# A change to a kernel

A Trainium2 kernel in raw Bass. Each change is traced through the code before it is run; then its result is given, and at the end why.

## The inputs

From the reference program:

~~~python
kernel_name = 'mk_xattn_ffn_d4_seqx_r4_09db22'
~~~

The reference program's inputs, by name, type and shape:

~~~text
x: float32 [4, 512, 256]
ctx_1024: float32 [4, 64, 256]
L0_xattn_Wq: float32 [256, 256]
L0_xattn_bq: float32 [256]
L0_xattn_Wkv: float32 [256, 512]
L0_xattn_bkv: float32 [512]
L0_xattn_Wo: float32 [256, 256]
L0_xattn_bo: float32 [256]
L0_ffn_router_w: float32 [256, 8]
L0_ffn_gate_proj: float32 [8, 256, 704]
L0_ffn_up_proj: float32 [8, 256, 704]
L0_ffn_down_proj: float32 [8, 704, 256]
L1_xattn_fm_w: float32 [16, 16]
L1_xattn_fm_b: float32 [16]
L1_xattn_fc_w: float32 [256, 512]
L1_xattn_fc_b: float32 [256]
L1_ffn_w_ln1: float32 [256]
L1_ffn_w_ln2: float32 [256]
L1_ffn_W_kvd: float32 [256, 64]
L1_ffn_W_qd: float32 [256, 64]
L1_ffn_W_ku: float32 [64, 128]
L1_ffn_W_qu: float32 [64, 128]
L1_ffn_W_vu: float32 [64, 256]
L1_ffn_W_ropeq: float32 [64, 128]
L1_ffn_W_ropek: float32 [256, 128]
L1_ffn_W_o: float32 [256, 256]
L1_ffn_Wg_s: float32 [256, 256]
L1_ffn_Wu_s: float32 [256, 256]
L1_ffn_Wd_s: float32 [256, 256]
L1_ffn_Wg_r: float32 [7, 256, 256]
L1_ffn_Wu_r: float32 [7, 256, 256]
L1_ffn_Wd_r: float32 [7, 256, 256]
L1_ffn_W_router: float32 [256, 7]
L1_ffn_routing_bias: float32 [7]
L2_ffn_w_gate: float32 [704, 256]
L2_ffn_w_up: float32 [704, 256]
L2_ffn_w_down: float32 [256, 704]
L3_xattn_w_q: float32 [256, 256]
L3_xattn_b_q: float32 [256]
L3_xattn_w_k: float32 [256, 256]
L3_xattn_b_k: float32 [256]
L3_xattn_w_v: float32 [256, 256]
L3_xattn_b_v: float32 [256]
L3_xattn_w_o: float32 [256, 256]
L3_xattn_b_o: float32 [256]
L3_ffn_Wg: float32 [256, 8]
L3_ffn_W1: float32 [8, 256, 512]
L3_ffn_W2: float32 [8, 256, 512]
L3_ffn_W3: float32 [8, 512, 256]
~~~

## The kernel

This version passes the check below. Parts that the changes do not touch are left out, as marked.

~~~python
from contextlib import ExitStack
import numpy as np
import concourse.bass as bass
from concourse import mybir
ALU = mybir.AluOpType
ACT = mybir.ActivationFunctionType
F32 = mybir.dt.float32
BF16 = mybir.dt.bfloat16
I32 = mybir.dt.int32
U32 = mybir.dt.uint32
AX_X = mybir.AxisListType.X
P = 128
B, S, D = 4, 512, 256
T = B * S // P
TB = S // P
KC = D // P
L = 64
H, HD = 16, 16
HC = H // KC
SCALE = HD ** -0.5
LAT = 64
HH = HD // 2
NE = 8
TOP = 2
# ... lines 25 to 31 left out
def _constants():
    p = np.arange(P)
    parts = {
# ... lines 35 to 61 left out
def within(n, count):
    return n if isinstance(n, int) else n.with_bounds(min_val=0, max_val=count - 1)
# ... lines 64 to 83 left out
def build(nc, ctx, ins, out):
    def sb(name, shape, dt=F32):
        return ctx.enter_context(nc.sbuf_tensor(name, shape, dt))
    consts = sb("consts", [P, ins["consts"].shape[1]])
    def const(k):
        return consts[:, CONST[k][0]:CONST[k][1]]
# ... lines 90 to 92 left out
    xn = sb("xn", [P, T, D])
# ... lines 94 to 118 left out
    def rows(name, n_in, n_out):
# ... lines 120 to 149 left out
    with ExitStack() as st:
        sem = Semaphores(nc, st, "p")
# ... lines 152 to 155 left out
        with nc.Block() as block:
            n_first = 5 + len(loads)
            @block.sync
            def _(sp):
                sp.dma_start(consts[:], ins["consts"]).then_inc(loaded, 16)
                sp.dma_start(x[:], ins["x"].rearrange("b (t p) d -> p (b t) d", p=P)).then_inc(loaded, 16)
                sp.dma_start(ctx_load[:], ins["ctx_1024"].rearrange("b l d -> (b l) d")
                             .rearrange("(k p) d -> p k d", p=P)).then_inc(loaded, 16)
                sp.dma_start(ctx_tok[:], ins["ctx_1024"].rearrange("b l d -> l b d")).then_inc(loaded, 16)
                sp.dma_start(w.fmb_row[:], ins["L1_xattn_fm_b"].partition_broadcast(P)).then_inc(loaded, 16)
                for dst, src in loads:
                    sp.dma_start(dst, src).then_inc(loaded, 16)
            @block.gpsimd
            def _(pool):
                pool.wait_ge(zeroed, 1)
                for h in range(HC):
                    pool.dma_start(w.fm[h * HD:(h + 1) * HD, h * HD:(h + 1) * HD],
                                   ins["L1_xattn_fm_wT"]).then_inc(diag, 16)
                    pool.dma_start(w.fmb[h * HD:(h + 1) * HD, :],
                                   ins["L1_xattn_fm_b"].rearrange("(p a) -> p a", a=1)).then_inc(diag, 16)
                pool.wait_ge(diag, 32 * HC)
            @block.vector
            def _(dve):
                nc.vector.memset(w.fm[:], 0.0).then_inc(zeroed, 1)
                dve.wait_ge(loaded, 16 * n_first)
                nc.vector.tensor_copy(ident_h[:], ident).then_inc(prep, 1)
                nc.vector.tensor_copy(causal_h[:], const("causal")).then_inc(prep, 1)
                nc.vector.tensor_copy(before_h[:], const("before")).then_inc(prep, 1)
                nc.vector.tensor_copy(ones_h[:], ones).then_inc(prep, 1)
                dve.wait_ge(diag, 32 * HC)
                nc.vector.tensor_scalar(w.fmb_neg[:], w.fmb[:], -1.0, None, ALU.mult).then_inc(prep, 1)
                dve.wait_ge(tr_done, 1)
                nc.vector.tensor_copy(ctxT[:].rearrange("p k b l -> p k (b l)"), tp[:]).then_inc(prep, 1)
                for k in range(KC):
                    nc.vector.tensor_copy(ctxT2[:, k], bcast(tp[:, k, :].rearrange("p (b l) -> p b l", b=B), 2, 2))\
                        .then_inc(prep, 1)
            @block.tensor
            def _(pe):
                pe.wait_ge(loaded, 16 * n_first)
                for t in range(B * L // P):
                    for k in range(KC):
                        last = nc.tensor.transpose(tp[:, k, t * P:(t + 1) * P], ctx_load[:, t, k * P:(k + 1) * P], ident)
                last.then_inc(tr_done, 1)
    def normalise(tag, x, xn, rms_weight=None, router=None, stats=None, stats_of_xn=None):
        with ExitStack() as st:
            sem = Semaphores(nc, st, tag)
            tmp = lambda n, s: st.enter_context(nc.sbuf_tensor(f"{tag}_{n}", s, F32))
            stats_done, step, rooted, xn_ready, turned, copied = (sem(n) for n in (
# ... lines 204 to 208 left out
            with nc.Block() as block:
                @block.vector
                def _(dve):
# ... lines 212 to 216 left out
                    nc.vector.tensor_tensor(dif[:], st6[:, :, 1], st6[:, :, 4], ALU.subtract).then_inc(step, 1)
                    nc.vector.tensor_tensor(m2[:], st6[:, :, 2], st6[:, :, 5], ALU.add).then_inc(step, 1)
                    dve.wait_ge(step, 3)
                    nc.vector.tensor_scalar(mean[:], mean[:], 0.5, None, ALU.mult).then_inc(step, 1)
                    nc.vector.tensor_tensor(dif[:], dif[:], dif[:], ALU.mult).then_inc(step, 1)
                    dve.wait_ge(step, 5)
                    nc.vector.tensor_scalar(dif[:], dif[:], 0.25, None, ALU.mult).then_inc(step, 1)
                    dve.wait_ge(step, 6)
                    nc.vector.scalar_tensor_tensor(var[:], m2[:], 1.0 / D, dif[:], ALU.mult, ALU.add).then_inc(step, 1)
# ... lines 226 to 228 left out
                    else:
                        nc.vector.tensor_tensor(dif[:], mean[:], mean[:], ALU.mult).then_inc(step, 1)
# ... lines 231 to 238 left out
                    for t in range(T):
                        if rms_weight is None:
                            nc.vector.tensor_scalar(xn[:, t, :], x[:, t, :], mean[:, t:t + 1], rstd[:, t:t + 1],
                                                    ALU.subtract, ALU.mult).then_inc(xn_ready, 1)
                        else:
                            nc.vector.scalar_tensor_tensor(xn[:, t, :], x[:, t, :], rstd[:, t:t + 1], rms_weight,
                                                           ALU.mult, ALU.mult).then_inc(xn_ready, 1)
# ... lines 246 to 252 left out
                def _(act):
                    act.preload_act_table(ACT.Sqrt)
                    act.wait_ge(step, 8 if rms_weight is None else 9)
                    nc.scalar.activation(root[:], var[:], ACT.Sqrt).then_inc(rooted, 1)
                    for t in range(T if stats_of_xn is None else 0):
                        act.wait_ge(turned, t + 1)
                        nc.scalar.copy(xnT[:, :, t * P:(t + 1) * P], tp[t % 4][:]).then_inc(copied, 1)
# ... lines 260 to 279 left out
    def cross_attention(tag, wq, wk, wv, wo, bq, bk, bv, bo, features=False):
        SG = 2 if features else 1
        VD = HD * SG
        OC = H * VD // P
        PAIRS = H // 2
        with ExitStack() as st:
            sem = Semaphores(nc, st, tag)
            tmp = lambda n, s: st.enter_context(nc.sbuf_tensor(f"{tag}_{n}", s, F32))
            ps = lambda n, s: st.enter_context(nc.psum_tensor(f"{tag}_{n}", s, F32))
            kd = tmp("kd", [P, B, SG, KC, HC, L])
            vd = tmp("vd", [P, B, PAIRS, 2, VD])
            sc = [ps(f"sc{j}", [P, KC, HC * L]) for j in range(2)]
# ... lines 292 to 294 left out
            tmp_p = lambda n, s: prep.enter_context(nc.sbuf_tensor(f"{tag}_{n}", s, F32))
            kT, vt, vz = tmp_p("kT", [P, SG, KC, B, L]), tmp_p("vt", [P, B, H, VD]), tmp_p("vz", [P, B, D])
            k_made, k_done, k_spread, v_made, v_done, v_exp, v_spread = (sem(n) for n in (
                "kmade", "kdone", "kspread", "vmade", "vdone", "vexp", "vspread"))
            with nc.Block() as block:
# ... lines 300 to 321 left out
                def _(act):
                    if features:
                        act.wait_ge(k_made, 1)
                        for s in range(SG):
                            nc.scalar.activation(kT[:, s].rearrange("p c b l -> p c (b l)"), qb[:], ACT.Exp,
                                                 bias=(w.fmb, w.fmb_neg)[s][:, 0:1], scale=(1.0, -1.0)[s])\
                                .then_inc(k_done, 1)
                        for b in range(B):
                            act.wait_ge(v_done, b + 1)
                            for s in range(SG):
                                nc.scalar.activation(vt[:, b, :, s * HD:(s + 1) * HD],
                                                     vz[:, b, :].rearrange("p (h d) -> p h d", d=HD), ACT.Exp,
                                                     scale=(1.0, -1.0)[s]).then_inc(v_exp, 1)
                @block.gpsimd
                def _(pool):
                    nc.gpsimd.tensor_tensor(x[:], x[:], bcast(bo[:], 1, T), ALU.add)
                @block.vector
                def _(dve):
                    if not features:
                        dve.wait_ge(k_made, 1)
                        for c in range(KC):
                            nc.vector.tensor_scalar(kT[:, 0, c].rearrange("p b l -> p (b l)"), qb[:, c, :],
                                                    bk[:, c:c + 1], SCALE, ALU.add, ALU.mult).then_inc(k_done, 1)
# ... lines 345 to 354 left out
                    dve.wait_ge(k_done, KC)
                    for b in range(B):
                        for s in range(SG):
                            for c in range(KC):
                                key = bcast(kT[:, s, c, b, :], 1, HC)
                                mask = bcast(const("head8"), 2, L)
                                nc.vector.tensor_tensor(kd[:, b, s, c], key, mask, ALU.mult).then_inc(k_spread, 1)
                    if features:
                        dve.wait_ge(k_spread, B * SG * KC)
                        nc.vector.tensor_scalar(kd[:].rearrange("p b s c h l -> p (b s c h l)"),
                                                kd[:].rearrange("p b s c h l -> p (b s c h l)"), D ** -0.5, None,
                                                ALU.mult).then_inc(k_spread, 1)
                        dve.wait_ge(v_exp, SG * B)
                    else:
                        dve.wait_ge(v_done, B)
# ... lines 370 to 374 left out
            qT = tmp("qT", [P, SG, KC, 2 * P])
# ... lines 376 to 379 left out
            q_made, q_done, sc_made, max_done, less_done, exp_done, sum_done, rec_done, pt_made, pt_half, o_made, \
                o_done, ot_made, ot_done, y_made, added = (sem(n) for n in (
                    "q", "qd", "sc", "max", "less", "exp", "sum", "rec", "pt", "ptd", "o", "od", "ot", "otd", "y", "added"))
            PAIR = T // 2
            with nc.Block() as block:
                @block.tensor
                def _(pe):
                    def queries(i):
                        for c in range(KC):
                            if features:
                                last = nc.tensor.matmul(qb[:, c, :], w.fm[:], xnT[:, c, bass.ts(i, 2 * P)], start=True, stop=True)
                            else:
                                for k in range(KC):
                                    last = nc.tensor.matmul(qb[:, c, :], wq[:, k, c * P:(c + 1) * P],
                                                            xnT[:, k, bass.ts(i, 2 * P)], start=(k == 0), stop=(k == KC - 1))
                        last.then_inc(q_made, 1)
                    def scores(i, j, b):
                        pe.wait_ge(q_done, (i + 1) * SG * KC)
# ... lines 398 to 402 left out
                        last.then_inc(sc_made, 1)
# ... lines 404 to 409 left out
                    def turn_probs(t, j):
                        pe.wait_ge(exp_done, t + 1)
# ... lines 412 to 423 left out
                    def values(t, j, b):
# ... lines 425 to 429 left out
                        last.then_inc(o_made, 1)
# ... lines 431 to 447 left out
                    queries(0)
                    scores(0, 0, 0)
                    body(0, first=True)
                    with pe.Fori(1, PAIR - 1) as i:
# ... lines 452 to 456 left out
                def _(act):
                    def queries(i):
                        act.wait_ge(q_made, i + 1)
                        for c in range(KC):
                            for s in range(SG):
                                nc.scalar.activation(qT[:, s, c, :], qb[:, c, :], ACT.Exp if features else ACT.Identity,
                                                     bias=(w.fmb, w.fmb_neg)[s][:, 0:1] if features else bq[:, c:c + 1],
                                                     scale=(1.0, -1.0)[s]).then_inc(q_done, 1)
                    def exponentials(t, j):
                        act.wait_ge(less_done, t + 1)
                        nc.scalar.activation(pr[j][:], pr[j][:], ACT.Exp).then_inc(exp_done, 1)
                    def copy_outputs(t, j):
                        act.wait_ge(ot_made, t + 1)
                        nc.scalar.copy(hoT[:].rearrange("p c q -> p (c q)"), ob[j][:]).then_inc(ot_done, 1)
                    def copy_probs(t, j):
                        for half in range(2):
                            act.wait_ge(pt_made, t * 2 + half + 1)
                            nc.scalar.copy(pT[:, 4 * half:4 * half + 4, :].rearrange("p r q -> p (r q)"), sc[j][:, half, :])\
                                .then_inc(pt_half, 1)
                    def body(i, first=False, last_pair=False):
# ... lines 477 to 480 left out
                        if not last_pair:
                            queries(i + 1)
# ... lines 483 to 488 left out
                    queries(0)
                    exponentials(0, 0)
                    body(0, first=True)
                    with act.Fori(1, PAIR - 1) as i:
# ... lines 493 to 496 left out
                def _(dve):
                    def less_maximum(t, j):
                        s3 = sc[j][:].rearrange("p c (h l) -> p (c h) l", l=L)
                        dve.wait_ge(sc_made, t + 1)
                        nc.vector.tensor_reduce(mx[:], s3, AX_X, ALU.max).then_inc(max_done, 1)
                        dve.wait_ge(max_done, t + 1)
                        nc.vector.tensor_tensor(pr[j][:], s3, bcast(mx[:], 2, L), ALU.subtract).then_inc(less_done, 1)
                    def sums(t, j):
                        dve.wait_ge(exp_done, t + 1)
                        nc.vector.tensor_reduce(sm[:], pr[j][:], AX_X, ALU.add).then_inc(sum_done, 1)
                        dve.wait_ge(sum_done, t + 1)
                        nc.vector.reciprocal(rs[j][:], sm[:]).then_inc(rec_done, 1)
                    def divide(t, j):
                        dve.wait_ge(rec_done, t + 1)
                        dve.wait_ge(o_made, t + 1)
                        nc.vector.tensor_tensor(ho[:], ob[j][:].rearrange("p (h d) -> p h d", d=VD),
                                                bcast(rs[j][:], 2, VD), ALU.mult).then_inc(o_done, 1)
# ... lines 514 to 519 left out
                    def body(i, first=False, last_pair=False):
                        t = i * 2
                        if not first:
                            divide(t - 1, 1)
# ... lines 524 to 526 left out
                        if not first:
                            add(t - 1)
                        divide(t, 0)
                        if not first:
                            statistics(t - 1)
                        sums(t + 1, 1)
                        if not last_pair:
                            less_maximum(t + 2, 0)
                        add(t)
                    less_maximum(0, 0)
                    body(0, first=True)
                    with dve.Fori(1, PAIR - 1) as i:
                        body(i)
                    body(PAIR - 1, last_pair=True)
                    divide(T - 1, 1)
                    statistics(T - 2)
# ... lines 543 to 555 stand in the diff
                @block.gpsimd
                def _(pool):
                    for t in (qa, qr, ka, kx, kr):
                        nc.gpsimd.memset(t[:], 0.0).then_inc(laid, 1)
                    nc.gpsimd.memset(va[:], 1.0).then_inc(laid, 1)
                @block.vector
                def _(dve):
                    heads = lambda m: m.rearrange("p (c h d) -> p c h d", c=KC, d=HH)
                    dve.wait_ge(laid, 6)
                    nc.vector.tensor_copy(qa[:, :, :, 0:HH], heads(w.qu[:]))
                    nc.vector.tensor_copy(qa[:, :, :, HH:HD], heads(w.ropeq[:]))
                    nc.vector.tensor_copy(ka[:, :, :, 0:HH], heads(w.ku[:]))
                    q = HH // 2
                    nc.vector.tensor_scalar(qr[:, :, :, HH:HH + q], heads(w.ropeq[:])[:, :, :, q:HH], -1.0, None, ALU.mult)
                    nc.vector.tensor_copy(qr[:, :, :, HH + q:HD], heads(w.ropeq[:])[:, :, :, 0:q])
                    for k in range(KC):
                        rk = heads(w.ropek[:, k, :])
                        nc.vector.tensor_copy(kx[:, k, :, :, HH:HD], rk)
                        nc.vector.tensor_scalar(kr[:, k, :, :, HH:HH + q], rk[:, :, :, q:HH], -1.0, None, ALU.mult)
                        nc.vector.tensor_copy(kr[:, k, :, :, HH + q:HD], rk[:, :, :, 0:q])
            with ExitStack() as s2:
                sem2 = Semaphores(nc, s2, f"{tag}p")
# ... lines 578 to 585 stand in the diff
                lat_made, lat_done, ka_made, kr_made, qa_made, qr_made, cos_k, sin_k, cos_q, sin_q, k_done, q_done, \
                    v_made, v_done = (sem2(n) for n in ("lat", "latd", "ka", "kr", "qa", "qr", "ck", "sk", "cq", "sq",
                                                        "k", "q", "v", "vd"))
                with nc.Block() as block:
                    @block.tensor
                    def _(pe):
                        for bank_read in (cos_k, sin_k, cos_q, sin_q, v_done):
                            pe.sem_inc(bank_read, 1)
                        with pe.Fori(0, B) as b:
                            tokens = lambda k: xnT[:, k, bass.ts(b, S)]
                            for n, wd in ((0, w.kvd), (1, w.qd)):
                                for k in range(KC):
                                    last = nc.tensor.matmul(lp[n][:], wd[:, k, :], tokens(k), start=(k == 0),
                                                            stop=(k == KC - 1))
                                last.then_inc(lat_made, 1)
                            pe.wait_ge(lat_done, b * 2 + 2)
                            for c in range(KC):
                                flat = lambda m: m.rearrange("p h d -> p (h d)")
                                pe.wait_ge(cos_k, b * KC + c + 1)
                                nc.tensor.matmul(pa[0][:], flat(ka[:, c]), lat[0][:], start=True, stop=False)
                                for k in range(KC):
                                    last = nc.tensor.matmul(pa[0][:], flat(kx[:, k, c]), tokens(k), start=False,
                                                            stop=(k == KC - 1))
                                last.then_inc(ka_made, 1)
                                pe.wait_ge(sin_k, b * KC + c + 1)
                                for k in range(KC):
                                    last = nc.tensor.matmul(pr_[0][:], flat(kr[:, k, c]), tokens(k), start=(k == 0),
                                                            stop=(k == KC - 1))
                                last.then_inc(kr_made, 1)
                                pe.wait_ge(cos_q, b * KC + c + 1)
                                nc.tensor.matmul(pa[1][:], flat(qa[:, c]), lat[1][:], start=True, stop=True)\
                                    .then_inc(qa_made, 1)
                                pe.wait_ge(sin_q, b * KC + c + 1)
                                nc.tensor.matmul(pr_[1][:], flat(qr[:, c]), lat[1][:], start=True, stop=True)\
                                    .then_inc(qr_made, 1)
                            pe.wait_ge(v_done, b + 1)
                            for t in range(TB):
                                last = nc.tensor.matmul(vp[:, t, :], lat[0][:, t * P:(t + 1) * P], w.vu[:],
                                                        start=True, stop=True)
                            last.then_inc(v_made, 1)
                    @block.scalar
                    def _(act):
                        with act.Fori(0, B) as b:
                            for n in range(2):
                                act.wait_ge(lat_made, b * 2 + n + 1)
                                nc.scalar.copy(lat[n][:], lp[n][:]).then_inc(lat_done, 1)
                            act.wait_ge(v_made, b + 1)
                            nc.scalar.copy(va[:, bass.ts(b, TB), :, 0:HD].rearrange("p t h d -> p (t h) d"),
# ... lines 634 to 667 stand in the diff
                sc = [ps2(f"sc{q}", [P, S]) for q in range(TB)]
                tp = [ps2(f"tp{n}", [P, TB, P]) for n in range(3)]
# ... lines 670 to 685 stand in the diff
                                nc.vector.tensor_reduce(nm[:, q:q + 1], sc[q][:, 0:(q + 1) * P], AX_X, ALU.max,
                                                        negate=True).then_inc(max_done, 1)
                        def copy(n):
                            dve.wait_ge(t_made, n * 3 + 2)
                            nc.vector.tensor_copy(pT[:, 4:7, :], tp[1][:, 0:3, :]).then_inc(t_copied, 1)
                        def divide(n):
                            dve.wait_ge(o_made, n + 1)
                            nc.vector.reciprocal(rc[:], ob[:, :, HD]).then_inc(rec_done, 1)
                            dve.wait_ge(rec_done, n + 1)
# ... lines 695 to 712 stand in the diff
                        act.preload_act_table(ACT.Exp)
                        with act.Fori(0, HEADS) as n:
                            for m, q in enumerate(reversed(range(TB))):
                                act.wait_ge(max_done, n * TB + m + 1)
                                nc.scalar.activation(pr[:, q, 0:(q + 1) * P], sc[q][:, 0:(q + 1) * P], ACT.Exp,
                                                     bias=nm[:, q:q + 1]).then_inc(exp_done, 1)
                            for g in (0, 2):
                                act.wait_ge(t_made, n * 3 + g + 1)
                                k = len(GROUPS[g])
                                nc.scalar.copy(pT[:, 4 * g:4 * g + k, :] if g < 2 else pT[:, 7:10, :], tp[g][:, 0:k, :])\
                                    .then_inc(t_copied, 1)
# ... lines 724 to 734 stand in the diff
                            for g, blocks in enumerate(GROUPS):
                                pe.wait_ge(exp_done, n * TB + (1, 2, 4)[g])
                                for q, k in blocks:
                                    last = nc.tensor.transpose(tp[g][:, place[q, k][1], :], pr[:, q, k * P:(k + 1) * P], ident)
                                last.then_inc(t_made, 1)
                        def values(n):
                            pe.wait_ge(t_copied, n * 3 + 3)
                            if positive(n):
                                pe.wait_ge(y_done, n)
                            for q in range(TB):
                                for k in range(q + 1):
                                    g, m = place[q, k]
                                    last = nc.tensor.matmul(ob[:, q, :], pT[:, (0, 4, 7)[g] + m, :],
                                                            va[:, within(n >> 4, B) * TB + k, n & 15, :], start=(k == 0), stop=(k == q))
                            last.then_inc(o_made, 1)
# ... lines 750 to 753 left out
                        with pe.Fori(1, HEADS - 1) as n:
# ... lines 755 to 757 left out
                        turn(HEADS - 1)
                        values(HEADS - 1)
            project_tokens(f"{tag}o", y, w.o1, x)
    def project_tokens(tag, y, wo, x):
        with ExitStack() as st:
            sem = Semaphores(nc, st, tag)
            yT = [st.enter_context(nc.sbuf_tensor(f"{tag}_yT{j}", [P, KC, P], F32)) for j in range(2)]
            tp = [st.enter_context(nc.psum_tensor(f"{tag}_tp{j}", [P, KC, P], F32)) for j in range(2)]
            op = [st.enter_context(nc.psum_tensor(f"{tag}_op{j}", [P, D], F32)) for j in range(2)]
            turned, copied, made, added = sem("turned"), sem("copied"), sem("made"), sem("added")
            with nc.Block() as block:
# ... lines 769 to 788 left out
                def _(act):
                    for t in range(T):
                        act.wait_ge(turned, t + 1)
                        if t >= 2:
                            act.wait_ge(made, t - 1)
                        nc.scalar.copy(yT[t % 2][:], tp[t % 2][:]).then_inc(copied, 1)
                @block.vector
                def _(dve):
                    for t in range(T):
                        dve.wait_ge(made, t + 1)
                        nc.vector.tensor_tensor(x[:, t, :], op[t % 2][:], x[:, t, :], ALU.add).then_inc(added, 1)
                        if t:
                            dve.wait_ge(added, t)
                            nc.vector.bn_stats(st6[:, t - 1, :], x[:, t - 1, :])
                    dve.wait_ge(added, T)
                    nc.vector.bn_stats(st6[:, T - 1, :], x[:, T - 1, :])
    def experts(tag, layer, x, wr, w_gate, w_up, w_down, F, rms_weight=None, shared=False, bias=None, outer=None,
# ... lines 806 to 809 left out
        assert NB % 2 == 1
        with ExitStack() as st:
            tmp = lambda n, s, dt=F32: st.enter_context(nc.sbuf_tensor(f"{tag}_{n}", s, dt))
# ... lines 813 to 816 left out
            with ExitStack() as s2:
                lp = s2.enter_context(nc.psum_tensor(f"{tag}_lp", [P, T, NE], F32))
                normalise(f"{tag}n", x, xn, rms_weight, (lp, wr, E), st6)
# ... lines 820 to 822 left out
            with ExitStack() as s2:
                sem = Semaphores(nc, s2, tag)
                got = s2.enter_context(nc.sbuf_tensor(f"{tag}_got", [P, RING, D], F32))
                shr = s2.enter_context(nc.sbuf_tensor(f"{tag}_shr", [P, T, D], F32)) if shared else None
                used, shr_got = sem("used"), sem("shr")
                if beside is not None:
                    beside.begin(s2)
                with nc.Block() as block:
                    if beside is not None:
                        @block.tensor
                        def _(pe):
                            beside.turn(pe)
                        @block.scalar
                        def _(act):
                            beside.copy(act)
                    @block.gpsimd
                    def _(pool):
                        if beside is not None:
                            beside.clear(pool)
                        for n in range(T * TOP):
                            if n >= RING:
                                pool.wait_ge(used, n - RING + 1 + (1 if shared else 0))
                            pool.indirect_dma_start(got[:, n % RING, :], None, y_slots[0:NB * P, :], bass.IndirectOffsetOnAxis(
                                ap=slot[n % TOP][:, n // TOP:n // TOP + 1], axis=0)).then_inc(rows_got[n % RING], 16)
                    @block.sync
                    def _(sp):
                        if beside is not None:
                            beside.load(sp)
                        if shared:
                            sp.dma_start(shr[:], y_slots[0:NS * P, :].rearrange("(t p) d -> p t d", p=P)).then_inc(shr_got, 16)
                    @block.vector
                    def _(dve):
# ... lines 855 to 859 left out
                        for n in range(T * TOP):
# ... lines 861 to 866 left out
                            nc.vector.scalar_tensor_tensor(into[:, t, :], got[:, n % RING, :], wt[k][:, t:t + 1], into[:, t, :],
                                                           ALU.mult, ALU.add).then_inc(used, 1)
# ... lines 869 to 872 left out
    def route(tag, lp, E, NS, wt, slot, owner, token, bias, x, outer):
        NB = NS + ROUTED
        with ExitStack() as st:
            sem = Semaphores(nc, st, f"{tag}r")
            tmp = lambda n, s, dt=F32: st.enter_context(nc.sbuf_tensor(f"{tag}r_{n}", s, dt))
            ps = lambda n, s: st.enter_context(nc.psum_tensor(f"{tag}r_{n}", s, F32))
# ... lines 879 to 881 left out
            both, base, pick = tmp("both", [P, T, NE], BF16), tmp("base", [P, T, NE]), [tmp(f"pick{k}", [P, T, NE]) for k in range(TOP)]
            sf = [tmp(f"sf{k}", [P, T]) for k in range(TOP)]
            cnt, over, nb, part, first = tmp("cnt", [P, NE]), tmp("over", [P, NE, T]), tmp("nb", [P, NE]), \
# ... lines 885 to 895 left out
            sent, hot, token_made = sem("sent"), sem("hot"), sem("token")
            lg_done, prob_done, max_done, idx_done, step, ranked, counted, weighed = (sem(n) for n in (
                "lgd", "prob", "max", "idx", "step", "rank", "count", "wt"))
            with nc.Block() as block:
# ... lines 900 to 917 left out
                def _(sp):
                    sp.dma_start(x_rows.rearrange("(t p) d -> p t d", p=P), xn[:]).then_inc(sent, 16)
                    sp.wait_ge(sent, 16)
                @block.gpsimd
                def _(pool):
                    if outer is not None:
                        nc.gpsimd.tensor_tensor(outer[:], outer[:], x[:], ALU.add)
                @block.scalar
                def _(act):
                    if bias is not None:
                        act.wait_ge(lg_done, 2)
                        nc.scalar.activation(lg[:, :, 0:E], lb[:, :, 0:E], ACT.Sigmoid).then_inc(prob_done, 1)
                    else:
                        act.wait_ge(weighed, 1)
                        for k in range(TOP):
                            nc.scalar.activation(wt[k][:], diff[:], ACT.Sigmoid, scale=(1.0, -1.0)[k]).then_inc(weighed, 1)
                @block.vector
                def _(dve):
# ... lines 936 to 943 left out
                    for t in range(T):
                        nc.vector.max(m8[:, t, :], lg[:, t, :]).then_inc(max_done, 1)
                    for t in range(T):
                        dve.wait_ge(max_done, t + 1)
# ... lines 948 to 955 left out
                    nc.vector.tensor_tensor(both[:], oh[0][:], oh[1][:], ALU.add).then_inc(step, 1)
                    if bias is None:
                        nc.vector.tensor_tensor(diff[:], m8[:, :, 0], m8[:, :, 1], ALU.subtract).then_inc(weighed, 1)
# ... lines 959 to 968 left out
                    nc.vector.tensor_tensor(over[:], bcast(cnt[:], 2, T), bcast(const("full"), 1, NE), ALU.is_gt).then_inc(step, 1)
# ... lines 970 to 972 left out
                    nc.vector.tensor_tensor(part[:], bcast(nb[:], 1, NE), const("tri8").rearrange("p (e f) -> p e f", e=NE),
                                            ALU.mult).then_inc(step, 1)
                    dve.wait_ge(step, 8)
                    nc.vector.tensor_reduce(first[:], part[:], AX_X, ALU.add).then_inc(step, 1)
# ... lines 977 to 986 left out
                    for k in range(TOP):
                        nc.vector.tensor_tensor(pick[k][:], oh[k][:], base[:], ALU.mult).then_inc(step, 1)
# ... lines 989 to 1035 left out
    def blocks(tag, w_gate, w_up, w_down, F, NB, experts_n, owner, token):
# ... lines 1037 to 1041 left out
        with ExitStack() as st:
            sem = Semaphores(nc, st, f"{tag}b")
            tmp = lambda n, s: st.enter_context(nc.sbuf_tensor(f"{tag}b_{n}", s, F32))
            ps = lambda n, s: st.enter_context(nc.psum_tensor(f"{tag}b_{n}", s, F32))
# ... lines 1046 to 1054 left out
            index_ready = sem("index")
            gu_in, d_in = ([sem(f"{n}{j}") for j in range(2)] for n in ("guin", "din"))
# ... lines 1057 to 1059 left out
            x_turned, x_copied, gate_made, up_made, sg_done, h_done, h_turned, h_copied, y_made, y_copied = (
                sem(n) for n in ("xt", "xc", "gate", "up", "sg", "h", "ht", "hc", "ymade", "yc"))
# ... lines 1062 to 1064 left out
            with nc.Block() as block:
                @block.sync
                def _(sp):
                    def expert(n):
                        return sp.value_load(owner[0:1, bass.ds(n, 1)], min_val=0, max_val=experts_n - 1)
                    def load_gate_up(e, j):
                        sp.dma_start(wg[j][:], w_gate[e].rearrange("(k p) f -> p k f", p=P)).then_inc(gu_in[j], 16)
                        sp.dma_start(wu[j][:], w_up[e].rearrange("(k p) f -> p k f", p=P)).then_inc(gu_in[j], 16)
                    def load_down(e, j):
                        sp.dma_start(wd[j][:, 0:FULL, :],
                                     w_down[e, 0:FULL * P, :].rearrange("(f p) d -> p f d", p=P)).then_inc(d_in[j], 16)
                        if F % P:
                            sp.dma_start(wd[j][0:F % P, FULL, :], w_down[e, FULL * P:F, :]).then_inc(d_in[j], 16)
                    def step(n, j, gate_up=True):
                        if gate_up:
                            e = expert(n + 2)
                            sp.wait_ge(up_made, n + 2)
                            load_gate_up(e, j)
                        e = expert(n + 1)
                        sp.wait_ge(y_made, n + 1)
                        load_down(e, 1 - j)
                    for used in (x_turned, up_made, y_made):
                        sp.sem_inc(used, 1)
# ... lines 1088 to 1238 left out
    def nearest_context(tag):
        with ExitStack() as st:
            sem = Semaphores(nc, st, tag)
            tmp = lambda n, s, dt=F32: st.enter_context(nc.sbuf_tensor(f"{tag}_{n}", s, dt))
            ps = lambda n, s: st.enter_context(nc.psum_tensor(f"{tag}_{n}", s, F32))
# ... lines 1244 to 1260 left out
                def _(pool):
                    nc.gpsimd.tensor_tensor(sqc[:], ctx_tok[:], ctx_tok[:], ALU.mult).then_inc(squared, 1)
# ... lines 1263 to 1343 left out
    def quantise(dve, jobs, done, base):
        J = len(jobs)
        v3 = lambda ap: ap.rearrange("p (b i) -> p b i", i=FP4_BLOCK)
        parts = []
        for dst, src, n, (am, sc, rc, a, mg), result, free in jobs:
# ... lines 1349 to 1352 left out
        for am, sc, rc, a, mg, src, dst, result, free in parts:
            nc.vector.tensor_reduce(am, src, AX_X, ALU.max, apply_absolute_value=True).then_inc(done, 1)
        for j, (am, sc, rc, a, mg, src, dst, result, free) in enumerate(parts):
            after(j, 1)
            nc.vector.tensor_scalar(rc, am, SIXTH_UP, 1e-12, ALU.mult, ALU.max).then_inc(done, 1)
        for am, sc, rc, a, mg, src, dst, result, free in parts:
            nc.vector.tensor_scalar(sc, am, SIXTH, 1e-12, ALU.mult, ALU.max).then_inc(done, 1)
        for j, (am, sc, rc, a, mg, src, dst, result, free) in enumerate(parts):
            after(j, 2)
            nc.vector.reciprocal(rc, rc).then_inc(done, 1)
        for j, (am, sc, rc, a, mg, src, dst, result, free) in enumerate(parts):
            after(j, 4)
            nc.vector.tensor_tensor(v3(a), src, bcast(rc, 2, FP4_BLOCK), ALU.mult).then_inc(done, 1)
        for j, (am, sc, rc, a, mg, src, dst, result, free) in enumerate(parts):
            after(j, 5)
            nc.vector.tensor_scalar(mg.bitcast(U32), a.bitcast(U32), EXPONENT, None, ALU.bitwise_and).then_inc(done, 1)
        for j, (am, sc, rc, a, mg, src, dst, result, free) in enumerate(parts):
            after(j, 6)
            nc.vector.tensor_scalar(mg, mg, 1.0, HALVES_OF_ONE, ALU.max, ALU.mult).then_inc(done, 1)
        for j, (am, sc, rc, a, mg, src, dst, result, free) in enumerate(parts):
            after(j, 7)
            nc.vector.tensor_tensor(a, a, mg, ALU.add).then_inc(done, 1)
        for j, (am, sc, rc, a, mg, src, dst, result, free) in enumerate(parts):
            after(j, 8)
            nc.vector.tensor_tensor(a, a, mg, ALU.subtract).then_inc(done, 1)
        for j, (am, sc, rc, a, mg, src, dst, result, free) in enumerate(parts):
# ... lines 1379 to 1384 left out
    class Fp4Weights:
# ... lines 1386 to 1390 left out
        def begin(self, st):
            sem = Semaphores(nc, st, self.tag)
# ... lines 1393 to 1440 left out
        def copy(self, act):
            for n, (m, parts, dst) in enumerate(self.jobs):
                act.wait_ge(self.turned, n + 1)
                nc.scalar.copy(dst, self.tp[n % 2][0:dst.shape[0], 0:dst.shape[1]]).then_inc(self.copied, 1)
    def fp4_feed_forward(tag, F, weights):
# ... lines 1446 to 1448 left out
        with ExitStack() as st:
            sem = Semaphores(nc, st, tag)
            tmp = lambda n, s: st.enter_context(nc.sbuf_tensor(f"{tag}_{n}", s, F32))
            ps = lambda n, s: st.enter_context(nc.psum_tensor(f"{tag}_{n}", s, F32))
# ... lines 1453 to 1594 left out
    with ExitStack() as st:
        stored = st.enter_context(nc.semaphore("stored"))
        with nc.Block() as block:
            @block.sync
            def _(sp):
                sp.dma_start(out.rearrange("b (t p) d -> p (b t) d", p=P), x[:]).then_inc(stored, 16)
                sp.wait_ge(stored, 16)
# ... lines 1602 to 1627 left out
~~~

## The check

Each version is built for the chip and then run in the instruction-level simulator with its race detector on. The run must end, and the outputs must be finite and agree with the reference within bounds. A version can fail by a data race, a semaphore race, a deadlock, NaN or inf, wrong values, a read of memory that it has not written, or a refusal by the build. The simulator fills memory that was never written with NaN and refuses most reads of bytes that still belong to an earlier tile. The race detector takes semaphore waits and drains, with what follows from them, as order. Queue order serves between TensorE's matmuls and transposes, except in the row-tile case below; on another engine it does not order a compute instruction's write after an earlier compute instruction's read, whatever the distance. It also counts as data races, when nothing orders them, two engines on one PSUM bank and 32-partition quadrant, reads included; two matmuls from different row tiles of one tiling mode into one bank and quadrant; and two Pool instructions in which different Q7 cores both read or both write the same 16 partitions, the cores being counted from each operand's start partition. A wait on an engine's compute instruction covers its earlier compute instructions. Most reads of SBUF or PSUM bytes last written under another tensor's name are refused, padding included.

## Change 1, to the kernel above

~~~diff
--- before.py
+++ after.py
@@ -543,13 +543,24 @@
                     add(T - 1)
                     statistics(T - 1)
     def latent_attention(tag, x):
+        PARTS = 3
+        Q_PARTS, K_PARTS = (0, 0, 1, 1, 0, 2, 1, 2), (0, 1, 0, 1, 2, 0, 2, 1)
+        assert len(Q_PARTS) * HD == P
         with ExitStack() as st:
             sem = Semaphores(nc, st, tag)
             tmp = lambda n, s: st.enter_context(nc.sbuf_tensor(f"{tag}_{n}", s, F32))
             ps = lambda n, s: st.enter_context(nc.psum_tensor(f"{tag}_{n}", s, F32))
             qa, qr, ka = (tmp(n, [LAT, KC, HC, HD]) for n in ("qa", "qr", "ka"))
             kx, kr = (tmp(n, [P, KC, KC, HC, HD]) for n in ("kx", "kr"))
-            qT, kT = tmp("qT", [P, B, KC, S]), tmp("kT", [P, B, KC, S])
+            stack = [st.enter_context(nc.sbuf_tensor(f"{tag}_stack_{n}", [P, 2 * HC, S], BF16)) for n in "kq"]
+            parts = nc.dram_tensor(f"{tag}_parts", [2, PARTS, B * KC, HC, HD, S], BF16, kind="Internal").ap()
+            stack_in = st.enter_context(nc.semaphore(f"{tag}_stack_in"))
+            STACKED = 16 * 2 * len(Q_PARTS)
+            def load_stacks(sp, o):
+                for n, order in enumerate((K_PARTS, Q_PARTS)):
+                    for g, part in enumerate(order):
+                        sp.dma_start(stack[n][g * HD:(g + 1) * HD, (o % 2) * HC:(o % 2 + 1) * HC, :],
+                                     parts[n, part, o].rearrange("h d s -> d h s")).then_inc(stack_in, 16)
             va = tmp("va", [P, T, H, HD + 1])
             laid = sem("laid")
             with nc.Block() as block:
@@ -578,8 +589,11 @@
                 ps2 = lambda n, s: s2.enter_context(nc.psum_tensor(f"{tag}p_{n}", s, F32))
                 tmp2 = lambda n, s: s2.enter_context(nc.sbuf_tensor(f"{tag}p_{n}", s, F32))
                 lat = [tmp2(f"lat{n}", [LAT, S]) for n in range(2)]
-                t1 = [tmp2(f"t1{n}", [P, S]) for n in range(2)]
-                t2 = [tmp2(f"t2{n}", [P, S]) for n in range(2)]
+                room = [xn[:, n * S // D:(n + 1) * S // D, :].rearrange("p t d -> p (t d)") for n in range(8)]
+                t1, t2, whole, rest = room[0:2], room[2:4], room[4:6], room[6:8]
+                split = [s2.enter_context(nc.sbuf_tensor(f"{tag}p_split{n}", [P, 2, PARTS, S], BF16)) for n in range(2)]
+                split_step = sem2("split_step")
+                split_done, stored = ([sem2(f"{n}{k}") for k in "kq"] for n in ("split", "stored"))
                 lp = [ps2(f"lp{n}", [LAT, S]) for n in range(2)]
                 pa, pr_ = [ps2(f"pa{n}", [P, S]) for n in range(2)], [ps2(f"pr{n}", [P, S]) for n in range(2)]
                 vp = ps2("vp", [P, TB, D])
@@ -634,34 +648,69 @@
                                            vp[:].rearrange("p t (h d) -> p (t h) d", d=HD)).then_inc(v_done, 1)
                     @block.vector
                     def _(dve):
-                        for summed in (k_done, q_done):
-                            dve.sem_inc(summed, 1)
-                        with dve.Fori(0, B * KC) as o:
+                        for free in (k_done, q_done, *split_done):
+                            dve.sem_inc(free, 1)
+                        def rotate(o):
                             dve.wait_ge(ka_made, o + 1)
                             dve.wait_ge(k_done, o + 1)
-                            nc.vector.tensor_tensor(t1[0][:], pa[0][:], const("cos"), ALU.mult).then_inc(cos_k, 1)
+                            nc.vector.tensor_tensor(t1[0], pa[0][:], const("cos"), ALU.mult).then_inc(cos_k, 1)
                             dve.wait_ge(kr_made, o + 1)
-                            nc.vector.tensor_tensor(t2[0][:], pr_[0][:], const("sin"), ALU.mult).then_inc(sin_k, 1)
+                            nc.vector.tensor_tensor(t2[0], pr_[0][:], const("sin"), ALU.mult).then_inc(sin_k, 1)
                             dve.wait_ge(qa_made, o + 1)
                             dve.wait_ge(q_done, o + 1)
-                            nc.vector.tensor_tensor(t1[1][:], pa[1][:], const("cos"), ALU.mult).then_inc(cos_q, 1)
+                            nc.vector.tensor_tensor(t1[1], pa[1][:], const("cos"), ALU.mult).then_inc(cos_q, 1)
                             dve.wait_ge(qr_made, o + 1)
-                            nc.vector.tensor_tensor(t2[1][:], pr_[1][:], const("sin"), ALU.mult).then_inc(sin_q, 1)
+                            nc.vector.tensor_tensor(t2[1], pr_[1][:], const("sin"), ALU.mult).then_inc(sin_q, 1)
+                        def split_parts(o):
+                            part = lambda n, k: split[n][:, o & 1, k, :]
+                            for n in range(2):
+                                dve.wait_ge((k_done, q_done)[n], o + 2)
+                                dve.wait_ge(stored[n], 16 * (o + 1))
+                                nc.vector.tensor_scalar(part(n, 0), whole[n], (1.0, SCALE)[n], None, ALU.mult)\
+                                    .then_inc(split_step, 1)
+                            for n in range(2):
+                                dve.wait_ge(split_step, o * 6 + 1 + n)
+                                nc.vector.scalar_tensor_tensor(rest[n], whole[n], (1.0, SCALE)[n], part(n, 0),
+                                                               ALU.mult, ALU.subtract).then_inc(split_step, 1)
+                            for n in range(2):
+                                dve.wait_ge(split_step, o * 6 + 3 + n)
+                                nc.vector.tensor_copy(part(n, 1), rest[n]).then_inc(split_step, 1)
+                            for n in range(2):
+                                dve.wait_ge(split_step, o * 6 + 5 + n)
+                                nc.vector.tensor_tensor(part(n, 2), rest[n], part(n, 1), ALU.subtract)\
+                                    .then_inc(split_done[n], 1)
+                        rotate(0)
+                        with dve.Fori(1, B * KC) as o:
+                            rotate(o)
+                            split_parts(o - 1)
+                        split_parts(B * KC - 1)
                     @block.gpsimd
                     def _(pool):
                         with pool.Fori(0, B * KC) as o:
-                            pool.wait_ge(sin_k, o + 2)
-                            nc.gpsimd.tensor_tensor(kT[:].rearrange("p b c s -> p (b c) s")[:, o, :], t1[0][:], t2[0][:],
-                                                    ALU.add).then_inc(k_done, 1)
-                            pool.wait_ge(sin_q, o + 2)
-                            nc.gpsimd.tensor_tensor(qT[:].rearrange("p b c s -> p (b c) s")[:, o, :], t1[1][:], t2[1][:],
-                                                    ALU.add).then_inc(q_done, 1)
+                            for n, (both, done) in enumerate(((sin_k, k_done), (sin_q, q_done))):
+                                pool.wait_ge(both, o + 2)
+                                pool.wait_ge(split_done[n], o + 1)
+                                nc.gpsimd.tensor_tensor(whole[n], t1[n], t2[n], ALU.add).then_inc(done, 1)
+                    @block.sync
+                    def _(sp):
+                        for n in range(2):
+                            sp.sem_inc(stored[n], 32)
+                        rows = parts.rearrange("n t o h d s -> n o (h d) t s")
+                        for o in range(B * KC):
+                            for n in range(2):
+                                sp.wait_ge(split_done[n], o + 2)
+                                sp.dma_start(rows[n, o], split[n][:, o % 2, :, :]).then_inc(stored[n], 16)
+                            if o in (1, 2):
+                                for n in range(2):
+                                    sp.wait_ge(stored[n], 16 * (o + 2))
+                                load_stacks(sp, o - 1)
+                        for n in range(2):
+                            sp.wait_ge(stored[n], 16 * (B * KC + 2))
             y = xn
             with ExitStack() as s2:
                 sem2 = Semaphores(nc, s2, f"{tag}a")
                 ps2 = lambda n, s: s2.enter_context(nc.psum_tensor(f"{tag}a_{n}", s, F32))
                 tmp2 = lambda n, s: s2.enter_context(nc.sbuf_tensor(f"{tag}a_{n}", s, F32))
-                qm = tmp2("qm", [P, S])
                 pr = tmp2("pr", [P, TB, S])
                 nm, rc = tmp2("nm", [P, TB]), tmp2("rc", [P, TB])
                 pT = tmp2("pT", [P, 12, P])
@@ -670,16 +719,17 @@
                 ob = ps2("ob", [P, TB, HD + 1])
                 GROUPS = [[(3, k) for k in range(4)], [(2, k) for k in range(3)], [(1, 0), (1, 1), (0, 0)]]
                 place = {qk: (n, m) for n, g in enumerate(GROUPS) for m, qk in enumerate(g)}
-                q_masked, sc_made, max_done, exp_done, t_made, t_copied, o_made, rec_done, y_done = (sem2(n) for n in (
-                    "qm", "sc", "max", "exp", "t", "tc", "o", "rec", "y"))
-                hs = const("head8")
+                sc_made, max_done, exp_done, t_made, t_copied, o_made, rec_done, y_done = (sem2(n) for n in (
+                    "sc", "max", "exp", "t", "tc", "o", "rec", "y"))
                 HEADS = B * H
                 with nc.Block() as block:
+                    @block.sync
+                    def _(sp):
+                        for o in range(2, B * KC):
+                            sp.wait_ge(sc_made, (o - 1) * HC * TB)
+                            load_stacks(sp, o)
                     @block.vector
                     def _(dve):
-                        def queries(n):
-                            nc.vector.tensor_scalar(qm[:], qT[:].rearrange("p b c s -> p (b c) s")[:, within(n >> 3, B * KC), :],
-                                                    hs[:, bass.ds(n & 7, 1)], SCALE, ALU.mult, ALU.mult).then_inc(q_masked, 1)
                         def maxima(n):
                             for m, q in enumerate(reversed(range(TB))):
                                 dve.wait_ge(sc_made, n * TB + m + 1)
@@ -695,18 +745,12 @@
                             nc.vector.tensor_tensor(
                                 y[:, bass.ts(within(n >> 4, B), TB), :].rearrange("p t (h d) -> p t h d", d=HD)[:, :, n & 15, :],
                                 ob[:, :, 0:HD], bcast(rc[:], 2, HD), ALU.mult).then_inc(y_done, 1)
-                        queries(0)
                         maxima(0)
-                        queries(1)
                         copy(0)
-                        with dve.Fori(1, HEADS - 1) as n:
+                        with dve.Fori(1, HEADS) as n:
                             maxima(n)
-                            queries(n + 1)
                             divide(n - 1)
                             copy(n)
-                        maxima(HEADS - 1)
-                        divide(HEADS - 2)
-                        copy(HEADS - 1)
                         divide(HEADS - 1)
                     @block.scalar
                     def _(act):
@@ -724,11 +768,12 @@
                     @block.tensor
                     def _(pe):
                         def scores(n):
-                            pe.wait_ge(q_masked, n + 1)
+                            pe.wait_ge(stack_in, STACKED)
+                            pe.wait_ge(stack_in, (n >> 3) * STACKED + STACKED)
+                            of_head = lambda m: stack[m][:, n & 15, :]
                             for q in reversed(range(TB)):
-                                nc.tensor.matmul(sc[q][:, 0:(q + 1) * P], qm[:, q * P:(q + 1) * P],
-                                                 kT[:].rearrange("p b c s -> p (b c) s")[:, within(n >> 3, B * KC), 0:(q + 1) * P],
-                                                 start=True, stop=False)
+                                nc.tensor.matmul(sc[q][:, 0:(q + 1) * P], of_head(1)[:, q * P:(q + 1) * P],
+                                                 of_head(0)[:, 0:(q + 1) * P], start=True, stop=False)
                                 nc.tensor.matmul(sc[q][:, q * P:(q + 1) * P], ident_h[:], causal_h[:], start=False,
                                                  stop=True).then_inc(sc_made, 1)
                         def turn(n):
~~~

### Trace

1. The diff, hunk by hunk.
- Hunk 1: `qT`, `kT` go. Added are two bf16 `stack` tensors [P, 16, S], the DRAM tensor `parts`, the semaphore `stack_in`, and `load_stacks`.
- Hunk 2: `t1`, `t2`, `whole`, `rest` become slices of `xn`. `split`, `split_step`, `split_done`, `stored` are new.
- Hunk 3: VectorE gets `rotate` and `split_parts`, Pool writes `whole`, and SP stores to `parts` and starts loads 0 and 1. `qm` goes.
- Hunk 4: `q_masked` and `hs` go; SP loads stacks 2..7 behind `sc_made`.
- Hunk 5: `queries` goes and the VectorE loop becomes `Fori(1, HEADS)`.
- Hunk 6: the score matmuls read `stack` behind `stack_in`.

2. Space. `qT` and `kT` held 4*2*512*4 = 16384 B each. Each `stack` holds 16*512*2 = 16384 B, so that part is equal. In the projection stage, `lat` 4096 + `t1`/`t2` 8192 = 12288 B becomes `lat` 4096 + `split` 2*6144 = 16384 B. The attention stage held at least `qm` 2048 + `pr` 8192 + `pT` 6144 + `nm`/`rc` 32 = 16416 B before the change. The two stages are not open together, so the old peak already covers the new one.

3. Are the `xn` slices sound? `n * S // D` = 2n, so room 7 is t = 14..15 of T = 16, and each room flattens to 512 floats. The tokens for the matmuls come from `xnT`, not `xn`. `y = xn` is written only in the next Block. The bytes keep the name `xn`, and each room is written before it is read. Closed.

4. Layout of `parts`. `flat` gives partition h*16+d. `rows[n, o]` is [(h d)=128, 3, 512], which matches `split[n][:, o % 2, :, :]`. A load takes `parts[n, part, o]` as [16, 8, 512] into partitions 16g..16g+15 and slots (o%2)*8..+8. Head n reads slot `n & 15` = ((n>>3)%2)*8 + (n&7), and n>>3 = b*2+c = o. For n = 27, o = 3 and the slot is 11 = 8+3. Correct.

5. Arithmetic. `Q_PARTS` and `K_PARTS` name eight pairs, which is all nine except (2,2). The contraction over 8*16 = 128 rows sums these products. Index 0 is k and index 1 is q, both in `load_stacks` and in `of_head`. SCALE = 0.25 is applied to q once, in part 0 and in `rest`. The dropped product is far below bf16 precision. The operands are bf16 from SBUF and the accumulation is fp32 PSUM, followed by the bf16 causal matmul. Legal and numerically sound.

6. VectorE internal order. `split_step` gains 6 per o. At o = 0 the waits are 1, 2, then 3, 4, then 5, 6; at o = 3 they start at 19. Each matches its producer. Can `rest[n]` be overwritten while the previous subtract reads it? The next split waits on `k_done` or `q_done` >= o+3. That comes from Pool's sum o+1, which waited on `split_done[n]` >= o+2, the increment of that subtract. Closed, and `whole` closes the same way.

7. Deadlock in the projection. `rotate(o)` needs sum o-1. That sum needs `split_done` >= o, which is `split_parts(o-2)`, already issued before `rotate(o)`. At o = 1 the initial 1 suffices. `split_parts(7)` needs sum 7, which needs split 6. SP's waits on `stored` reach 16*10 = 160 = 32 + 8*16. Nothing cycles.

8. What do the `stored[n]` waits prove? SP starts it at 32 and each store adds 16. `split_parts(2)` waits for `stored[n]` >= 48, meant as "store 0 has landed", before it rewrites half 0 of `split[n]`. Store 1 is issued after `split_done[n]` >= 3, which is split 1. Split 1 waited only for `stored` >= 32, the initial value. SP has no wait on store 0 before it issues store 1: at o = 1 the code goes `sp.wait_ge(split_done[n], o + 2)`, then `sp.dma_start(...)`. Both stores can therefore be in flight on one semaphore.

9. Does queue order rescue step 8? The Trainium skill's DMA page states that each DMA raises its semaphore through up to 16 independently finishing engines. It also says that with two DMAs in flight on one semaphore, a wait for the first can pass on the second's early increments, and that completion is not FIFO per issuing engine. So 48 = 32 + 16 can be met by a mixture from stores 0 and 1. The suspicion stands: half 0 of `split` may still be being read.

10. The same shape guards the DRAM read. At o = 1, after issuing store 1, SP does `sp.wait_ge(stored[n], 16 * (o + 2))` = 48 and then `load_stacks(sp, 0)` reads `parts[n, part, 0]`. At o = 2 it waits for 64 with up to 80 coming. Only the final wait for 160 names a full total.

11. `stack_in`. A load set is 16 DMAs, 256 counts. Load 0 is issued at o = 1 and load 1 at o = 2. No wait on `stack_in` stands between them, nor before the end of that Block's SP body. `scores(0)` waits for 256 while up to 512 counts can be arriving. Any mixture of the two sets can meet it, and slots 8..15 filling says nothing of slots 0..7. The second wait at n = 0 is also 256 and adds nothing.

12. Later trips of `stack_in`. Load 2 is issued at `sc_made` >= 32, that is heads 0..7. Load 3 is issued at `sc_made` >= 64, that is heads 8..15, whose scores waited only for 512. So load 3 can be in flight with load 2 when `scores(16)` waits for 768. The overwrite direction is sound: load 2 enters slots 0..7 only after heads 0..7 have their `sc_made`, which rides on a TensorE matmul after the `stack` read. The last, n = 56..63, waits for 2048, the exact total.

13. VectorE in attention. `maxima(n)`, `divide(n-1)`, `copy(n)` for n = 1..63 and then `divide(63)` give the old sequence without `queries`. The only wait on `q_masked` went with it. Closed.

14. Weighing. Layout, values, space and VectorE ordering close. What stays open is a family of waits on shared DMA semaphores that different increments can meet: `stored[n]` >= 48 first, in `split_parts(2)` and before `load_stacks(sp, 0)`, then `stack_in` >= 256. The data races on `split`, `parts` and `stack` follow from it, so the semaphore race ranks first. The forecast is a semaphore race; a pass would need DMAs of one queue to be taken as finishing in order.

Verdict before the run: it fails with a semaphore race (chance of passing: 27 in 100).

### Result

The version failed with a semaphore race.

~~~text
SemaphoreRace: SP (I-3845) waits for semaphore $241 l1p_storedk >= 48, which can be met by SP (I-3837) (incremented it to 48) and also by SP (I-3841) (incremented it to 64): on hardware the wait may pass after either.
~~~

## Trying a fix

Step 10 found it: SP I-3845 is the wait for 48 on `l1p_storedk` before `load_stacks(sp, 0)`; I-3837 and I-3841 are stores 0 and 1, both in flight. Steps 8, 11 and 12 name the same slip on `split` and `stack_in`. Both counters need successive sets ordered.

~~~diff
--- before.py
+++ after.py
@@ -558,4 +558,6 @@
             STACKED = 16 * 2 * len(Q_PARTS)
             def load_stacks(sp, o):
+                if o:
+                    sp.wait_ge(stack_in, o * STACKED)
                 for n, order in enumerate((K_PARTS, Q_PARTS)):
                     for g, part in enumerate(order):
@@ -700,8 +702,7 @@
                             for n in range(2):
                                 sp.wait_ge(split_done[n], o + 2)
+                                sp.wait_ge(stored[n], 16 * (o + 2))
                                 sp.dma_start(rows[n, o], split[n][:, o % 2, :, :]).then_inc(stored[n], 16)
                             if o in (1, 2):
-                                for n in range(2):
-                                    sp.wait_ge(stored[n], 16 * (o + 2))
                                 load_stacks(sp, o - 1)
                         for n in range(2):
~~~

Store o now starts only at 32 + 16*o, and load set o only at 256*o. Later increments are therefore ordered after those that VectorE's 48 or TensorE's 256 counts. Stores o-1 have landed before their loads. The new waits name only earlier DMAs, so no cycle arises. No space is added. A fault that the first one hid in the attention Block remains the main risk; a pass is likely. Chance of passing: 85 in 100.

The patched version stopped with an error in the simulator.

~~~text
RuntimeError: Attempt to update semaphore #236 e3b_up but uncleared and last updated by l1_stack_in
~~~

### A second try, on top of the first

The first race is gone: the run now gets past both attention stages and stops in a later stage, so another fault that it hid shows. Semaphore 236 served as `l1_stack_in`, was released at its final count of 8 * 256 = 2048, and was handed out again as `e3b_up` without a clear. The change takes it with `st.enter_context(nc.semaphore(...))`, whereas its neighbour `laid` and the `stored` and `split_done` semaphores come from `Semaphores`, which likely clears what it hands out; its body is left out. A repair can clear `stack_in` before reuse. Taking it from the same `sem` does so where `laid` is already cared for, and lasts as long as `st`, so both Blocks can use it. No other printed line of the change takes a bare semaphore.

~~~diff
--- before.py
+++ after.py
@@ -555,5 +555,5 @@
             stack = [st.enter_context(nc.sbuf_tensor(f"{tag}_stack_{n}", [P, 2 * HC, S], BF16)) for n in "kq"]
             parts = nc.dram_tensor(f"{tag}_parts", [2, PARTS, B * KC, HC, HD, S], BF16, kind="Internal").ap()
-            stack_in = st.enter_context(nc.semaphore(f"{tag}_stack_in"))
+            stack_in = sem("stack_in")
             STACKED = 16 * 2 * len(Q_PARTS)
             def load_stacks(sp, o):
~~~

The semaphore now has the lifetime and the likely clearing of `laid`. TensorE's heads 56 to 63 wait for the exact 2048, so no load is pending when `st` closes and a clear cannot meet a late increment. Counts and space are unchanged. What is left open is the unseen clearing inside `Semaphores`, and the values, which only a complete run compares; a pass is likely. Chance of passing: 88 in 100.

The patched version passed the check.

The run confirms both patches together; it was not repeated on a chip, and neither wait was tested alone. The waits cure the race on the shared counts, and `sem("stack_in")` cures the uncleared reuse. That `Semaphores` clears what it hands out was a guess at left-out lines, which the run supports. Stores o and o-1 of one n no longer overlap, nor do successive load sets; a semaphore per half of `split` could keep the stores' overlap.

## Why change 1 failed

Among DMA increments on one semaphore, one that a wait did not count is harmless only when it is ordered after the wait or after the increments that were counted. The Trainium skill's DMA page gives the ground: a DMA's engines finish independently. Before the change `qT` and `kT` stayed in SBUF, with no DMA between them and the score matmuls.

The second rule, from the simulator's error: a semaphore released at a nonzero count and handed out again under a new name has to be cleared first.

A chip could be harmed by the first fault (not run): SP could load `parts` before store 0 has landed, or VectorE rewrite `split` while it is still read. The skill reports stale bytes from this pattern.

The trace in hindsight. The forecast was right, by the true cause. Steps 8 to 10 decided it, and they hold; step 10 describes the reported wait exactly. The twin wait in `split_parts(2)` and the `stack_in` waits of steps 11 and 12 were not reported, since the run stopped at the first race. The patched version orders them too: SP waits for store o-1 before store o, and for `o * STACKED` before each later load set.

The trace missed one thing: step 1 lists `stack_in` without noting that it is taken with `nc.semaphore` while its neighbours come from `Semaphores`. That showed only after the race was gone. Steps 8 to 10 rest on printed lines; the dtypes of `ident_h` and `causal_h` in step 5, the calls of `scores` in steps 11 and 12 and the body of `Semaphores` do not.

To carry over. When several DMAs, loads or stores, count on one semaphore, check for each wait below the full issued total whether a later DMA on that semaphore can already be in flight. Where one can, give that later DMA its own semaphore, or issue it only after that wait has passed or the counted increments have all arrived, or let the wait name the full total. Check also that each new semaphore is cleared before its number is used again.
